# Quantised text-image transformer block with attention and a routed expert MLP

A Trainium2 kernel in raw Bass, and a series of changes to it. Each change is traced through the code, then its result is given.

The kernel runs eight groups of four sequences through token quantisation, layer norms, attention, and a gated MLP with one shared and three routed expert blocks. Each engine has its own instruction stream: the first and last groups are written out and the middle ones run in a `Fori` loop. Within a group, `among(s)` and `between(j)` interleave small tasks with the 13 attention steps and the 24 gate-up iterations, so that the down-projection of the previous group and the normalisation of the next one overlap the current group. Work passes through eight PSUM banks that several tasks reuse, and through small rotating SBUF buffers such as `th` and `hg`. Counting semaphores, most of them wrapped in `Count` with a fixed number of increments per group, order the hand-overs.

## The inputs

The reference program's inputs, by name, type and shape:

~~~text
x: float32 [32, 3, 84, 84]
x_txt: int32 [32, 128]
L0_tok_conv_w: float32 [192, 3, 16, 16]
L0_tok_conv_b: float32 [192]
L0_tok_pos_table: float32 [1024, 192]
L0_txt_weight: float32 [50257, 192]
L0_attn_Wq: float32 [192, 192]
L0_attn_bq: float32 [192]
L0_attn_Wk: float32 [192, 192]
L0_attn_bk: float32 [192]
L0_attn_Wv: float32 [192, 192]
L0_attn_bv: float32 [192]
L0_attn_alphas: float32 [12, 6]
L0_ffn_shared_gate: float32 [192, 384]
L0_ffn_shared_up: float32 [192, 384]
L0_ffn_shared_down: float32 [384, 192]
L0_ffn_routed_gate: float32 [3, 192, 384]
L0_ffn_routed_up: float32 [3, 192, 384]
L0_ffn_routed_down: float32 [3, 384, 192]
L0_ffn_router_w: float32 [192, 3]
L0_ffn_routing_bias: float32 [3]
~~~

## The kernel

This version passes the check below. Parts that the changes do not touch are left out, as marked.

~~~python
from contextlib import ExitStack
import concourse.bass as bass
from concourse import mybir
ALU = mybir.AluOpType
ACT = mybir.ActivationFunctionType
F32 = mybir.dt.float32
F32R = mybir.dt.float32r
BF16 = mybir.dt.bfloat16
I32 = mybir.dt.int32
AX = mybir.AxisListType.X
P = 128
B = 32
NB = 4
G = B // NB
TXT = 128
IMG = 25
S = TXT + IMG
PAD = 160
COLS = NB * PAD
T = NB + 1
D = 192
HEADS = 12
HD = D // HEADS
QUADS = HEADS // 4
KCONV = 6
QKC = 2 * D // P
E = 4
CH = 3
EC = E * CH
HALF = COLS // 2
NORD = 6
LEVELS = 1024.0
QMIN, QMAX = -127.0, 126.0
ROUND = 12582912.0
EPS = 1e-5
C_QK, C_V, C_R, C_GU = 0, 2 * D, 3 * D, 3 * D + 4
WCOLS = 3664
WPIECE = WCOLS // 8
PROD_Q = [0, 1, 0, 1, 2, 0]
PROD_K = [0, 1, 1, 0, 0, 2]
# ... lines 41 to 44 left out
    def __init__(self, handle, per):
        self.handle, self.per = handle, per
    def wait(self, eng, g, k=None):
        eng.wait_ge(self.handle, g * self.per + (self.per if k is None else k))
def build(nc, a):
    ctx = ExitStack()
    with ctx:
        def sb(name, shape, dt=F32):
            return ctx.enter_context(nc.sbuf_tensor(name, shape, dt))
        def sem(name):
            return ctx.enter_context(nc.semaphore(name))
        def count(name, per):
            return Count(sem(name), per)
        ps = ctx.enter_context(nc.psum_tensor("ps", [P, 8, 512], F32))
        w_hi = sb("w_hi", [P, 2, WCOLS], F32R)
        w_lo = sb("w_lo", [P, 2, WCOLS], F32R)
        w_down = sb("w_down", [P, EC, D])
        w_conv = sb("w_conv", [P, KCONV, D])
        ident = sb("ident", [P, P])
# ... lines 64 to 75 left out
        stats = sb("stats", [P, 2, T, 6])
        mv = sb("mv", [P, 2, T, 2])
        var_eps = sb("var_eps", [P, 2, T])
        rstd = sb("rstd", [P, 2, T])
# ... lines 80 to 82 left out
        x2t = sb("x2t", [P, 3, COLS], F32R)
        qk_parts = sb("qk_parts", [P, QKC, 3, COLS], BF16)
        q_stack = sb("q_stack", [P, HEADS, COLS], BF16)
        k_stack = sb("k_stack", [P, HEADS, COLS], BF16)
        v_txt = sb("v_txt", [P, NB, HEADS, 32])
        v_img = sb("v_img", [P, NB, QUADS, 32])
        pick = sb("pick", [P, NB, 32])
        mx = sb("mx", [P, P])
        NM = NB * HEADS + NB * QUADS
        neg_max = sb("neg_max", [NM, 2, P], BF16)
        hid = sb("hid", [P, EC, COLS])
        flat = hid[:].rearrange("p e c -> p (e c)")
        prob_t = [flat[:, i * 4 * S:(i + 1) * 4 * S].rearrange("p (h c) -> p h c", h=4) for i in range(2)]
        prob_i = [flat[:, (8 + i) * S:(9 + i) * S] for i in range(2)]
        pos_in = flat[:, 3700:3700 + D]
        CT0 = EC // 2 * COLS - NB * QUADS * P
        ctxt = flat[:, CT0:CT0 + NB * QUADS * P].rearrange("p (b t c) -> p b t c", b=NB, t=QUADS)
        w_stage = [flat[:, i * 2 * WPIECE:(i + 1) * 2 * WPIECE].rearrange("p (k c) -> p k c", k=2) for i in range(4)]
        qk_rest_txt = sb("qk_rest_txt", [P, NB, TXT])
        qk_rest_img = sb("qk_rest_img", [P, NB, IMG])
        ctxi = sb("ctxi", [P, QUADS, P])
        rsum = sb("rsum", [P, HEADS])
        th = sb("th", [P, 2, HALF])
        hg = sb("hg", [P, 2, HALF])
        rt = sb("rt", [P, 8, T, 3])
        logits = sb("logits", [4, T * P])
        alpha_t = flat[0:NORD, 4580:4580 + HEADS]
        cheb = flat[0:NORD, 4600:4600 + NORD * S]
        q_tab = flat[0:HEADS, 5600:5600 + 3 * NORD * PAD // 2].bitcast(BF16).rearrange("h (n c) -> h n c", c=PAD)
        q_tab_rest = h2[0:HEADS].rearrange("h t d -> h (t d)")[:, 0:NORD * S]
        w_loaded = [sem(f"w_loaded{i}") for i in range(4)]
        w_high, w_split = sem("w_high"), sem("w_split")
        small_loaded, late_loaded, down_loaded, consts_ready, tab_ready, tab_stored = (sem(n) for n in ("small_loaded", "late_loaded", "down_loaded", "consts_ready", "tab_ready", "tab_stored"))
        tab_loaded, tab_mm, tab_part, tables_in, k_tail_in, pos_ready = sem("tab_loaded"), sem("tab_mm"), sem("tab_part"), sem("tables_in"), sem("k_tail_in"), sem("pos_ready")
        ids_in, patches_in, emb_in = count("ids_in", 16), count("patches_in", 16), count("emb_in", 16 * NB)
        conv_done = count("conv_done", 1)
        quant, img_tokens = count("quant", 1), count("img_tokens", 1)
        q_a, q_b, clear_done, eps_ready, passed = count("q_a", 1), count("q_b", 1), sem("clear_done"), sem("eps_ready"), sem("passed")
        ln_stat, ln_mv, ln_eps, rstd_ready = ([count(f"{n}{k}", T) for k in (1, 2)] for n in ("ln_stat", "ln_mv", "ln_eps", "rstd_ready"))
        tok_kept, v_biased = count("tok_kept", 1), count("v_biased", 1)
        xn1_normed = count("xn1_normed", T)
        xn1_done, x1t_done, x1_high, x1_split = count("xn1_done", T), count("x1t_done", T), count("x1_high", T), count("x1_split", T)
        xn2_done, x2t_done, x2_high, x2_split = count("xn2_done", T), count("x2t_done", T), count("x2_high", T), count("x2_split", T)
        qk_done, qk_high, qk_sub, qk_mid, qk_low = (count(n, 2 * QKC) for n in ("qk_done", "qk_high", "qk_sub", "qk_mid", "qk_low"))
        nm_stored = count("nm_stored", 16 * 3)
        parts_stored, stacks_in = count("parts_stored", 16 * 4), count("stacks_in", 16 * 9)
        v_mm, v_all_done, v_txt_done, v_img_mm, v_img_done = count("v_mm", NB + 1), count("v_all_done", 1), count("v_txt_done", NB), count("v_img_mm", 1), count("v_img_done", 1)
# ... lines 130 to 133 left out
        ct_done, ct_recip, ct_norm, added = count("ct_done", T), count("ct_recip", T), count("ct_norm", T), count("added", T)
        r_copied, r_turned = count("r_copied", 1), count("r_turned", 1)
        r_mm, r_z, r_exp, r_step, gates_ready = count("r_mm", 1), count("r_z", 1), count("r_exp", 1), count("r_step", 8), count("gates_ready", 1)
        gu_done, tanh_done, hg_done, hid_done = count("gu_done", 4 * EC), count("tanh_done", 2 * EC), count("hg_done", 2 * EC), count("hid_done", 2 * EC)
        down_done, comb_done, out_stored = count("down_done", E * T), count("comb_done", E * T), count("out_stored", 16 * (1 + NB))
        parts_d = nc.dram_tensor("parts_scratch", (2, 3, D, COLS), BF16).ap()
        nm_d = nc.dram_tensor("neg_max_scratch", (2, NB, HEADS, S), BF16).ap()
        qtab_d = nc.dram_tensor("qtab_scratch", (3, NORD, HEADS, NB, PAD), BF16).ap()
        QK_BANK = [7, 6]
        GU_BANKS = [(0, 1), (3, 4), (2, 5)]
        V_BANK = [6, 4, 6, 3]
        CTX_BANK = [6, 6, 6, 6, 7]
        X2_BANK = [7, 7, 7, 7, 6]
        X1_BANK = [6, 7, 6, 7, 6]
        def between(j):
            return {0: [("ctx", 4)], 1: [("norm1", 2)], 2: [("x1", 0), ("norm1", 3)], 3: [("x1", 1), ("norm1", 4)], 4: [("x1", 2), ("norm2", 3)],
                    5: [("x1", 3), ("norm2", 4)], 6: [("x1", 4)], 7: [("x2", 3)], 8: [("x2", 4)],
                    9: [("qk", 0), ("qk", 1)], 10: [("qk", 2), ("qk", 3)], 11: [("qk", 4), ("qk", 5)],
                    13: [("router", 0)], 15: [("logits", 0), ("gates", 0)], 16: [("gates", 1)], 17: [("gates", 2)],
                    18: [("gates", 3)], 19: [("gates", 4)], 20: [("gates", 5)]}.get(j, [])
        NORMED_EARLY = 2
        def among(s):
            return {0: [("quant", 1)], 1: [("quant", 2)], 2: [("stat", 0), ("stat", 1)], 3: [("stat", 2), ("stat", 3)],
                    4: [("ctx", 0), ("stat", 4)], 5: [("mv", t) for t in range(T)],
                    6: [("norm2", 0)], 7: [("x2", 0), ("ctx", 1)], 8: [("norm1", 0)],
                    9: [("norm2", 1), ("norm1", 1)], 10: [("x2", 1), ("ctx", 2)],
                    12: [("norm2", 2), ("unit", E * T - 2), ("x2", 2), ("unit", E * T - 1), ("ctx", 3)]}.get(s, [])
        FIRST = 2 * T
        WITH_VALUES = FIRST + 4
        SLOT = [1, 2, 5, 9]
        def unit(u, tail=False):
            v = u % FIRST
            if u < FIRST:
                bank = 6 + v % 2
            elif tail:
                bank = 2 + v % 2
            else:
                bank = 2 if u < WITH_VALUES - 1 else 7 if u < WITH_VALUES + len(SLOT) else 5 if u == E * T - 2 else 2
            return v // 2, v % 2 + 2 * (u // FIRST), bank
        def unit_after(s):
            return [WITH_VALUES + i for i in range(len(SLOT)) if SLOT[i] == s]
        PV_BANK = [5, 2]
        out_g = a["out"].rearrange("(g b) s d -> g b s d", b=NB)
        def qk_source(i):
            if i % 2 == 0:
                return ps[:, QK_BANK[i % 2], 0:NB * TXT].rearrange("p (b c) -> p b c", b=NB)
            return ps[:, QK_BANK[i % 2], 0:NB * 32].rearrange("p (b c) -> p b c", b=NB)[:, :, 0:IMG]
        def qk_part(i, k):
            c = slice(0, TXT) if i % 2 == 0 else slice(TXT, S)
            return qk_parts[:, i // 2, k].rearrange("p (b c) -> p b c", b=NB)[:, :, c]
        def qk_rest_of(i):
            return qk_rest_txt[:] if i % 2 == 0 else qk_rest_img[:]
        def pass_waits(eng):
            eng.sem_inc(passed, 1)
        block = ctx.enter_context(nc.Block())
        @block.sync
        def _(sp):
# ... lines 191 to 198 left out
            SHARES = [(0, 0, P, 0, 0), (1, 0, D - P, 0, P), (1, D - P, P, 1, 0), (2, 0, P, 1, 2 * P - D)]
            def load_product(stack, qk, i, parts):
                sp.dma_start(stack[HD * i:HD * (i + len(parts))].rearrange("r h c -> r (h c)"),
                             parts_d[qk, parts[0]:parts[-1] + 1].rearrange("s (d h) c -> (s d) (h c)", d=HD)
                             ).then_inc(stacks_in.handle, 16)
# ... lines 204 to 236 left out
            def store_out(n):
                comb_done.wait(sp, n, FIRST + 2 * NB)
                pass_waits(sp)
                sp.dma_start(out_g[n, :, IMG:S, :].rearrange("b s d -> s b d"), h2[:, 0:NB, :]
                             ).then_inc(out_stored.handle, 16)
                comb_done.wait(sp, n)
                pass_waits(sp)
                for b in range(NB):
                    sp.dma_start(out_g[n, b, 0:IMG, :], h2[32 * b:32 * b + IMG, NB, :]
                                 ).then_inc(out_stored.handle, 16)
# ... lines 247 to 276 left out
            def group(g, first=False, left=2):
                load_neg_max(g)
                if left > 1:
                    load_tokens(g + 2)
                if not first:
                    store_out(g - 1)
                if left:
                    exchange(g + 1)
# ... lines 285 to 293 left out
        def _(pool):
# ... lines 295 to 309 left out
            def add_v_bias(n):
                tok_kept.wait(pool, n)
                nc.gpsimd.tensor_tensor(h1[:], h1[:], v_bias[:].unsqueeze(1).broadcast_to([P, T, D]), ALU.add
                                        ).then_inc(v_biased.handle, 1)
            def inv_std(n, k, t0, t1):
                ln_mv[k].wait(pool, n, t1)
                nc.gpsimd.tensor_tensor(var_eps[:, k, t0:t1], mv[:, k, t0:t1, 1], eps[:, t0:t1], ALU.add
                                        ).then_inc(ln_eps[k].handle, t1 - t0)
                ln_eps[k].wait(pool, n, t1)
                nc.gpsimd.tensor_tensor(rstd[:, k, t0:t1], var_eps[:, k, t0:t1], minus_half[:, t0:t1], ALU.pow
                                        ).then_inc(rstd_ready[k].handle, t1 - t0)
            def low_parts(n):
                for i in range(2 * QKC):
                    qk_mid.wait(pool, n, i + 1)
                    nc.gpsimd.tensor_tensor(qk_part(i, 2), qk_rest_of(i), qk_part(i, 1), ALU.subtract
                                            ).then_inc(qk_low.handle, 1)
# ... lines 326 to 329 left out
            def group(g, left=1):
                if left:
                    gather(g + 1)
                add_v_bias(g)
                inv_std(g, 1, 0, 1)
                if left:
                    inv_std(g + 1, 0, 0, T)
                inv_std(g, 1, 1, 2)
                inv_std(g, 1, 2, 3)
                inv_std(g, 1, 3, T)
                if left:
                    low_parts(g + 1)
# ... lines 342 to 346 left out
        def _(act):
            def high_x(n, t, done, high, xt, bank):
                done.wait(act, n, t + 1)
                nc.scalar.activation(xt[:, 0:2, P * t:P * (t + 1)],
                                     ps[:, bank, 0:2 * P].rearrange("p (k c) -> p k c", k=2), ACT.Copy
                                     ).then_inc(high.handle, 1)
            def twice(n, t):
                xn1_normed.wait(act, n, t + 1)
                nc.scalar.activation(xn[0][:, t, D:2 * P], xn[0][:, t, P:D], ACT.Copy).then_inc(xn1_done.handle, 1)
            def keep_tokens(n):
                if not (isinstance(n, int) and n == 0):
                    comb_done.wait(act, n - 1, FIRST - 1)
                quant.wait(act, n)
                img_tokens.wait(act, n)
                nc.scalar.activation(h1[:], tok[:], ACT.Copy).then_inc(tok_kept.handle, 1)
            def high_qk(n, i):
                if i == 0:
                    parts_stored.wait(act, n, 0)
                qk_done.wait(act, n, i + 1)
                nc.scalar.activation(qk_part(i, 0), qk_source(i), ACT.Identity, bias=qk_bias[:, i // 2:i // 2 + 1]
                                     ).then_inc(qk_high.handle, 1)
# ... lines 368 to 376 left out
            def copy_logits(g):
                r_mm.wait(act, g)
                nc.scalar.activation(logits[:, 0:NB * TXT], ps[0:4, 6, 0:NB * TXT], ACT.Copy)
                nc.scalar.activation(logits[:, NB * TXT:T * P], ps[0:4, 7, 0:P], ACT.Copy).then_inc(r_copied.handle, 1)
            def router_exp(g):
                r_z.wait(act, g)
                nc.scalar.activation(rt[:, 1], rt[:, 0], ACT.Exp, scale=-1.0).then_inc(r_exp.handle, 1)
            def tanh(g, j):
                gu_done.wait(act, g, 2 * j + 1)
                if j >= 2:
                    hg_done.wait(act, g, j - 1)
                nc.scalar.activation(th[:, j % 2], ps[:, GU_BANKS[j % 3][0], 0:HALF], ACT.Tanh, scale=0.5
                                     ).then_inc(tanh_done.handle, 1)
            def neg_high(g):
                mt_done.wait(act, g)
                nc.scalar.activation(neg_max[:, 0], ps[0:NM, 5, 0:P], ACT.Copy, scale=-1.0
                                     ).then_inc(nm_high.handle, 1)
            def high_weights(i):
                act.wait_ge(w_loaded[i % 4], 16 * (i // 4 + 1))
                nc.scalar.activation(w_hi[:, :, WPIECE * i:WPIECE * (i + 1)], w_stage[i % 4], ACT.Copy
                                     ).then_inc(w_high, 1)
# ... lines 398 to 409 left out
            def values(g, batches):
                for b in batches:
                    v_mm.wait(act, g, b + 2)
                    nc.scalar.activation(v_txt[:, b, :, 0:HD], ps[:, V_BANK[b], 0:D].rearrange("p (h d) -> p h d", d=HD), ACT.Copy
                                         ).then_inc(v_txt_done.handle, 1)
            def img_values(g):
                added.wait(act, g, 0)
                v_mm.wait(act, g, 1)
                nc.scalar.activation(v_all, ps[:, 7, 0:D], ACT.Copy).then_inc(v_all_done.handle, 1)
            def group(g, first=False, left=1):
                keep_tokens(g)
                img_values(g)
                values(g, [0, 1])
                neg_high(g)
                values(g, [2, 3])
                if first:
                    act.wait_ge(w_split, 8)
                for s in range(NB * QUADS + 1):
                    if s < NB * QUADS:
                        exps(g, s)
                    for what, t in among(s):
                        if what == "x2":
                            high_x(g, t, x2t_done, x2_high, x2t, X2_BANK[t])
                if left:
                    for t in range(NORMED_EARLY):
                        twice(g + 1, t)
                for j in range(2 * EC):
                    tanh(g, j)
                    for what, i in between(j - 1):
                        if what == "norm1" and left:
                            twice(g + 1, i)
                    for what, i in between(j):
                        if what == "x2":
                            high_x(g, i, x2t_done, x2_high, x2t, X2_BANK[i])
                        if what == "router":
                            copy_logits(g)
                        if what == "logits":
                            router_exp(g)
                        if what == "x1" and left:
                            high_x(g + 1, i, x1t_done, x1_high, x1t, X1_BANK[i])
                        if what == "qk" and left:
                            high_qk(g + 1, i)
            group(0, first=True)
            with act.Fori(1, G - 1) as g:
                group(g)
            group(G - 1, left=0)
        @block.vector
        def _(dve):
            v = nc.vector
            def quantise(n, step):
                e = tok[:, 0:NB]
                if step == 0:
                    emb_in.wait(dve, n)
                    v.tensor_scalar(e, e, LEVELS, QMIN, ALU.mult, ALU.max).then_inc(q_a.handle, 1)
                if step == 1:
                    q_a.wait(dve, n)
                    v.tensor_scalar(e, e, QMAX, ROUND, ALU.min, ALU.add).then_inc(q_b.handle, 1)
                if step == 2:
                    q_b.wait(dve, n)
                    v.tensor_scalar(e, e, ROUND, 1.0 / LEVELS, ALU.subtract, ALU.mult).then_inc(quant.handle, 1)
                if step == 3:
                    conv_done.wait(dve, n)
                    if not (isinstance(n, int) and n == 0):
                        tok_kept.wait(dve, n - 1)
                    v.tensor_tensor(tok[:, NB], ps[:, 4, 0:D], pos_bias[:], ALU.add).then_inc(img_tokens.handle, 1)
            def stat(n, k, t, src):
                v.bn_stats(stats[:, k, t], src[:, t]).then_inc(ln_stat[k].handle, 1)
            def mean_var(n, k, t):
                ln_stat[k].wait(dve, n, t + 1)
                pass_waits(dve)
                v.bn_aggr(mv[:, k, t], stats[:, k, t]).then_inc(ln_mv[k].handle, 1)
            def norm(n, k, t, src, done):
                rstd_ready[k].wait(dve, n, t + 1)
                if not (isinstance(n, int) and n == 0):
                    (x2t_done if k else x1t_done).wait(dve, n - 1, t + 1)
                m, r = mv[:, k, t, 0:1], rstd[:, k, t:t + 1]
                ins = v.tensor_scalar(xn[k][:, t, 0:D], src[:, t], m, r, ALU.subtract, ALU.mult)
                if k:
                    ins = v.tensor_scalar(xn[k][:, t, D:2 * P], src[:, t, P:D], m, r, ALU.subtract, ALU.mult)
                ins.then_inc(done.handle, 1)
            def split_x(n, t, high, split, xt, bank):
                high.wait(dve, n, t + 1)
                src, c = ps[:, bank, 0:2 * P], slice(P * t, P * (t + 1))
                v.tensor_tensor(xt[:, 2, c], src[:, 0:P], xt[:, 0, c].bitcast(F32), ALU.subtract)
                v.tensor_tensor(xt[64:P, 1, c], src[64:P, P:2 * P], xt[64:P, 1, c].bitcast(F32), ALU.subtract
                                ).then_inc(split.handle, 1)
            def split_qk(n, i):
                qk_high.wait(dve, n, i + 1)
                if i >= 2:
                    qk_low.wait(dve, n, i - 1)
                v.scalar_tensor_tensor(qk_rest_of(i), qk_source(i), qk_bias[:, i // 2:i // 2 + 1], qk_part(i, 0),
                                       ALU.add, ALU.subtract).then_inc(qk_sub.handle, 1)
                qk_sub.wait(dve, n, i + 1)
                v.tensor_copy(qk_part(i, 1), qk_rest_of(i)).then_inc(qk_mid.handle, 1)
            def values(g):
                v_img_mm.wait(dve, g)
                v.tensor_copy(v_img[:, :, :, 0:HD], ps[:, 7, 0:D].rearrange("p (b t d) -> p b t d", b=NB, d=HD)
                              ).then_inc(v_img_done.handle, 1)
# ... lines 508 to 515 left out
            def neg_low(g):
                nm_high.wait(dve, g)
                v.scalar_tensor_tensor(neg_max[:, 1], ps[0:NM, 5, 0:P], -1.0, neg_max[:, 0],
                                       ALU.mult, ALU.subtract).then_inc(nm_done.handle, 1)
            def copy_ctx(g, s):
                b, t, bank = s // QUADS, s % QUADS, PV_BANK[s % 2]
                pv_done.wait(dve, g, s + 1)
                v.tensor_copy(ctxt[:, b, t], ps[:, bank, 0:TXT])
                v.tensor_copy(ctxi[:, t, 32 * b:32 * b + IMG], ps[:, bank, TXT:S]).then_inc(pv_copied.handle, 1)
            def add_ctx(g, t):
# ... lines 526 to 529 left out
                v.tensor_tensor(ctx_n[:].rearrange("p (h d) -> p h d", d=HD), c[:, :, 0:HD],
                                rsum[:].unsqueeze(2).broadcast_to([P, HEADS, HD]), ALU.mult
                                ).then_inc(ct_norm.handle, 1)
                ct_norm.wait(dve, g, t + 1)
                if t == 0:
                    v_biased.wait(dve, g)
                v.tensor_tensor(h1[:, t], ctx_n[:], h1[:, t], ALU.add).then_inc(added.handle, 1)
                added.wait(dve, g, t + 1)
                stat(g, 1, t, h1)
                mean_var(g, 1, t)
            def gates(g, k):
                z, e, p, keep, w, tmp = rt[:, 0], rt[:, 1], rt[:, 2], rt[:, 3], rt[:, 4], rt[:, 5]
                if k == 0:
                    r_turned.wait(dve, g)
                    v.tensor_tensor(z, ps[:, 6, 0:4 * T].rearrange("p (t e) -> p t e", e=4)[:, :, 0:3], r_bias[:], ALU.add
                                    ).then_inc(r_z.handle, 1)
                if k == 1:
                    r_exp.wait(dve, g)
                    v.tensor_scalar(e, e, 1.0, None, ALU.add).then_inc(r_step.handle, 1)
                    r_step.wait(dve, g, 1)
                    v.reciprocal(p, e).then_inc(r_step.handle, 1)
                if k == 2:
                    r_step.wait(dve, g, 2)
                    v.tensor_tensor(tmp[:, :, 0], p[:, :, 0], p[:, :, 1], ALU.is_ge)
                    v.tensor_tensor(tmp[:, :, 1], p[:, :, 0], p[:, :, 2], ALU.is_ge)
                    v.tensor_tensor(tmp[:, :, 2], p[:, :, 1], p[:, :, 2], ALU.is_ge).then_inc(r_step.handle, 1)
                if k == 3:
                    r_step.wait(dve, g, 3)
                    v.tensor_tensor(keep[:, :, 0], tmp[:, :, 0], tmp[:, :, 1], ALU.max)
                    v.tensor_tensor(keep[:, :, 2], tmp[:, :, 1], tmp[:, :, 2], ALU.min)
                    v.tensor_scalar(rt[:, 6, :, 0], tmp[:, :, 0], -1.0, 1.0, ALU.mult, ALU.add).then_inc(r_step.handle, 1)
                    r_step.wait(dve, g, 4)
                    v.tensor_tensor(keep[:, :, 1], rt[:, 6, :, 0], tmp[:, :, 2], ALU.max)
                    v.tensor_scalar(keep[:, :, 2], keep[:, :, 2], -1.0, 1.0, ALU.mult, ALU.add).then_inc(r_step.handle, 1)
                if k == 4:
                    r_step.wait(dve, g, 5)
                    v.tensor_tensor(w, keep, p, ALU.mult).then_inc(r_step.handle, 1)
                    r_step.wait(dve, g, 6)
                    v.tensor_reduce(rt[:, 6, :, 1], w, AX, ALU.add).then_inc(r_step.handle, 1)
                if k == 5:
                    r_step.wait(dve, g, 7)
                    v.reciprocal(rt[:, 6, :, 2], rt[:, 6, :, 1]).then_inc(r_step.handle, 1)
                    r_step.wait(dve, g, 8)
                    v.scalar_tensor_tensor(rt[:, 7], w, 0.5, rt[:, 6, :, 2].unsqueeze(2).broadcast_to([P, T, 3]),
                                           ALU.mult, ALU.mult).then_inc(gates_ready.handle, 1)
            def hidden(g, j):
                hf, ec = j // EC, j % EC
                bg, bu = GU_BANKS[j % 3]
                tanh_done.wait(dve, g, j + 1)
                v.scalar_tensor_tensor(hg[:, j % 2], th[:, j % 2], 1.0, ps[:, bg, 0:HALF], ALU.add, ALU.mult
                                       ).then_inc(hg_done.handle, 1)
                hg_done.wait(dve, g, j + 1)
                gu_done.wait(dve, g, 2 * j + 2)
                v.tensor_tensor(hid[:, ec, HALF * hf:HALF * (hf + 1)], hg[:, j % 2], ps[:, bu, 0:HALF], ALU.mult
                                ).then_inc(hid_done.handle, 1)
            def combine(n, u, tail=False):
                t, e, bank = unit(u, tail)
                if u == 0:
                    out_stored.wait(dve, n, 0)
                down_done.wait(dve, n, u + 1)
                if e:
                    comb_done.wait(dve, n, u)
                v.scalar_tensor_tensor(h2[:, t], ps[:, bank, 0:D], rt[:, 7, t, e - 1:e] if e else 0.5,
                                       h2[:, t] if e else h1[:, t], ALU.mult, ALU.add).then_inc(comb_done.handle, 1)
            def low_weights(i):
                dve.wait_ge(w_high, i + 1)
                c = slice(WPIECE * i, WPIECE * (i + 1))
                v.tensor_tensor(w_lo[:, :, c], w_stage[i % 4], w_hi[:, :, c].bitcast(F32), ALU.subtract
                                ).then_inc(w_split, 1)
            v.memset(q_tab[:, :, S:PAD], 0.0)
            v.memset(q_stack[BIAS0:P].rearrange("p h (b c) -> p (h b) c", c=PAD)[:, :, S:PAD], 0.0)
            v.memset(qk_parts[:].rearrange("p t s (b c) -> p (t s b) c", c=PAD)[:, :, S:PAD], 0.0)
            dve.wait_ge(tab_mm, 1)
            tab = ps[0:HEADS, 6:8, 0:NORD * S // 2].rearrange("h k (n c) -> h k n c", c=S)
            part = [q_tab[:, NORD * i:NORD * (i + 1), 0:S].rearrange("h (k n) c -> h k n c", k=2) for i in range(3)]
            rest = q_tab_rest.rearrange("h (k n c) -> h k n c", k=2, c=S)
            v.tensor_copy(part[0], tab).then_inc(tab_part, 1)
# ... lines 607 to 612 left out
            dve.wait_ge(small_loaded, 16 * 5)
            v.tensor_tensor(pos_bias[:], pos_bias[:], pos_in, ALU.add).then_inc(pos_ready, 1)
            dve.wait_ge(pos_ready, 1)
            for k in range(4):
# ... lines 617 to 619 left out
            for t in range(T):
                stat(0, 0, t, tok)
            for t in range(T):
                mean_var(0, 0, t)
# ... lines 624 to 644 left out
            def group(g, first=False, left=1):
                if not first:
                    combine(g - 1, 0)
                for s in range(NB * QUADS):
                    maxima(g, s)
                    if not first and s < FIRST - 1:
                        combine(g - 1, s + 1)
                neg_low(g)
                values(g)
                if first:
                    for i in range(4, 8):
                        low_weights(i)
                for i in range(4):
                    if left and i == 2:
                        quantise(g + 1, 3)
                    if not first:
                        combine(g - 1, FIRST + i)
                if left:
                    quantise(g + 1, 0)
                def event(what, i):
                    if what == "ctx":
                        add_ctx(g, i)
                    if what == "norm2":
                        norm(g, 1, i, h1, xn2_done)
                    if what == "x2":
                        split_x(g, i, x2_high, x2_split, x2t, X2_BANK[i])
                    if what == "gates":
                        gates(g, i)
                    if what == "unit" and not first:
                        combine(g - 1, i)
                    if left:
                        if what == "quant":
                            quantise(g + 1, i)
                        if what == "stat":
                            if i == 0:
                                quant.wait(dve, g + 1)
                                img_tokens.wait(dve, g + 1)
                            stat(g + 1, 0, i, tok)
                        if what == "mv":
                            mean_var(g + 1, 0, i)
                        if what == "norm1":
                            norm(g + 1, 0, i, tok, xn1_normed)
                        if what == "x1":
                            split_x(g + 1, i, x1_high, x1_split, x1t, X1_BANK[i])
                        if what == "qk":
                            split_qk(g + 1, i)
                for s in range(NB * QUADS + 1):
                    if not first:
                        for u in unit_after(s):
                            combine(g - 1, u)
                    if s:
                        copy_ctx(g, s - 1)
                    for what, i in among(s):
                        event(what, i)
                for j in range(2 * EC):
                    hidden(g, j)
                    for what, i in between(j):
                        event(what, i)
            group(0, first=True)
            with dve.Fori(1, G - 1) as g:
                group(g)
            group(G - 1, left=0)
            for u in range(E * T):
                combine(G - 1, u, tail=True)
        @block.tensor
        def _(pe):
            mm = nc.tensor.matmul
            def split_mm(out, w, x, lhs_is_x):
                passes = ((w_hi, 0, 0), (w_hi, 0, 2), (w_lo, 0, 0), (w_hi, 1, 1), (w_lo, 1, 1))
                for i, (wt, wk, xk) in enumerate(passes):
                    l, r = wt[:, wk, w], x(xk)
                    if lhs_is_x:
                        l, r = r, l
                    ins = mm(out, l, r, start=(i == 0), stop=(i == 4))
                return ins
            def conv(n):
                patches_in.wait(pe, n)
                for c in range(KCONV):
                    ins = mm(ps[:, 4, 0:D], patches[:, c], w_conv[:, c], start=(c == 0), stop=(c == KCONV - 1))
                ins.then_inc(conv_done.handle, 1)
            def turn(n, t, x, xn_done, done, bank):
                xn_done.wait(pe, n, t + 1)
                nc.tensor.transpose(ps[:, bank, 0:P], x[:, t, 0:P], ident[:])
                nc.tensor.transpose(ps[:, bank, P:2 * P], x[:, t, P:2 * P], ident[:]).then_inc(done.handle, 1)
            def turn_x1(n, t):
                if t >= 2:
                    x1_split.wait(pe, n, t - 1)
                turn(n, t, xn[0], xn1_done, x1t_done, X1_BANK[t])
# ... lines 733 to 739 left out
            def values_all(g):
                img = slice(NB * TXT, T * P)
                split_mm(ps[:, 7, 0:D], slice(C_V, C_V + D), lambda k: x1t[:, k, img], True).then_inc(v_mm.handle, 1)
            def values(g, b):
                if b == 2:
                    v_txt_done.wait(pe, g, 1)
                split_mm(ps[:, V_BANK[b], 0:D], slice(C_V, C_V + D), lambda k: x1t[:, k, P * b:P * (b + 1)], True
                         ).then_inc(v_mm.handle, 1)
# ... lines 748 to 765 left out
            def scores_by_query(g, s):
                if s >= 2:
                    max_done.wait(pe, g, s - 1)
                scores(q_stack, k_stack, slice(0, MAX0), s // QUADS, s % QUADS, 2 * (s % 2), s1_done)
            def scores_by_key(g, s):
                if s % QUADS == 0:
                    nm_in[s // QUADS].wait(pe, g)
                if s >= 2:
                    exp_done.wait(pe, g, s - 1)
                scores(k_stack, q_stack, slice(0, P), s // QUADS, s % QUADS, 3 * (s % 2), s2_done)
# ... lines 776 to 779 left out
                if s >= 2:
                    pv_copied.wait(pe, g, s - 1)
                for i in range(4):
                    mm(ps[32 * i:32 * i + 32, bank, 0:S], v_txt[:, b, 4 * t + i], prob_t[s % 2][:, i],
                       start=True, stop=False)
                for i in range(4):
                    q = slice(32 * i, 32 * i + 32)
                    ins = mm(ps[q, bank, 0:S], v_img[q, b, t], prob_i[s % 2][q], start=False, stop=True)
                ins.then_inc(pv_done.handle, 1)
            def turn_ctx(g, t):
                pv_copied.wait(pe, g, QUADS * min(t + 1, NB))
                if t == NB:
                    x2_split.wait(pe, g, 3)
                elif t:
                    added.wait(pe, g, t)
                for k in range(QUADS):
                    src = ctxt[:, t, k] if t < NB else ctxi[:, k]
                    ins = nc.tensor.transpose(ps[:, CTX_BANK[t], P * k:P * (k + 1)], src, ident[:])
                ins.then_inc(ct_done.handle, 1)
            def turn_x2(g, t, first, left):
                if 0 < t < 3:
                    x2_split.wait(pe, g, t)
                if t < 3 and not first:
                    comb_done.wait(pe, g - 1, WITH_VALUES + len([s for s in SLOT if s < [7, 10, 12][t]]))
                if t >= 3 and left:
                    x1_split.wait(pe, g + 1, t + 1)
                turn(g, t, xn[1], xn2_done, x2t_done, X2_BANK[t])
            def router(g, left):
                x2_split.wait(pe, g)
                if left:
                    qk_sub.wait(pe, g + 1)
                for bank, c in ((6, slice(0, NB * TXT)), (7, slice(NB * TXT, T * P))):
                    ins = split_mm(ps[0:4, bank, 0:c.stop - c.start], slice(C_R, C_R + 4), lambda k: x2t[:, k, c], False)
                ins.then_inc(r_mm.handle, 1)
            def turn_logits(g):
                r_copied.wait(pe, g)
                pass_waits(pe)
                for t in range(T):
                    ins = nc.tensor.transpose(ps[:, 6, 4 * t:4 * t + 4], logits[:, P * t:P * (t + 1)], ident[0:4, 0:4])
                ins.then_inc(r_turned.handle, 1)
            def gate_up(g, j):
                hf, ec = j // EC, j % EC
                if j == 0:
                    x2_split.wait(pe, g, 3)
                if j == EC:
                    x2_split.wait(pe, g)
                if j >= 3:
                    hid_done.wait(pe, g, j - 2)
                for k in range(2):
                    c = C_GU + 2 * P * ec + P * k
                    split_mm(ps[:, GU_BANKS[j % 3][k], 0:HALF], slice(c, c + P),
                             lambda x: x2t[:, x, HALF * hf:HALF * (hf + 1)], False).then_inc(gu_done.handle, 1)
            def down(n, u, tail=False):
                t, e, bank = unit(u, tail)
                if u == 0:
                    hid_done.wait(pe, n, EC + EC // 2)
                if u == FIRST:
                    hid_done.wait(pe, n)
                if u >= 2:
                    comb_done.wait(pe, n, u if u > FIRST and u != WITH_VALUES - 1 and not tail else u - 1)
                for c in range(CH):
                    ins = mm(ps[:, bank, 0:D], hid[:, CH * e + c, P * t:P * (t + 1)], w_down[:, CH * e + c],
                             start=(c == 0), stop=(c == CH - 1))
                ins.then_inc(down_done.handle, 1)
# ... lines 844 to 859 left out
            def group(g, first=False, left=1):
                if not first:
# ... lines 862 to 864 left out
                    down(g - 1, 1)
                    hid_done.wait(pe, g - 1)
                stacks_in.wait(pe, g)
                for s in range(NB * QUADS):
# ... lines 869 to 873 left out
                    if not first and s == 10:
                        comb_done.wait(pe, g - 1, FIRST)
                    if s == 10:
                        values_all(g)
# ... lines 878 to 896 left out
                v_txt_done.wait(pe, g)
                def event(what, i):
                    if what == "ctx":
                        turn_ctx(g, i)
                    if what == "x2":
                        turn_x2(g, i, first, left)
                    if what == "router":
                        router(g, left)
                    if what == "logits":
                        turn_logits(g)
                    if what == "unit" and not first:
                        pv_copied.wait(pe, g, NB * QUADS - (i < E * T - 1))
                        down(g - 1, i)
                    if left:
                        if what == "x1":
                            if i < 2:
                                added.wait(pe, g, i + 4)
                            turn_x1(g + 1, i)
                        if what == "qk":
                            if i == 0:
                                x1_split.wait(pe, g + 1)
                            if i < 2:
                                x2_split.wait(pe, g, i + 4)
                            qk(g + 1, i)
                for s in range(NB * QUADS + 1):
# ... lines 922 to 928 left out
                    if s == 2 and not first:
                        comb_done.wait(pe, g - 1, WITH_VALUES)
                    if s:
                        context(g, s - 1)
                    for what, i in among(s):
                        event(what, i)
                if first:
                    pe.wait_ge(w_split, 8)
                    pe.wait_ge(down_loaded, 16)
                for j in range(2 * EC):
                    if j == 2 and not first:
                        comb_done.wait(pe, g - 1)
                    gate_up(g, j)
                    for what, i in between(j):
                        event(what, i)
            group(0, first=True)
            with pe.Fori(1, G - 1) as g:
# ... lines 946 to 949 left out
def chebyshev_tables():
    import numpy as np
    def orders(x):
        t = [np.ones_like(x), x]
        while len(t) < NORD:
            t.append(2 * x * t[-1] - t[-2])
        return np.stack(t)
# ... lines 957 to 965 left out
def kernel(**inputs):
# ... lines 967 to 1032 left out
    aps = {k: nc.dram_tensor("in_" + k, x.shape, mybir.dt.from_np(x.dtype), kind="ExternalInput").ap() for k, x in arrays.items()}
    aps["out"] = nc.dram_tensor("out", (B, S, D), F32, kind="ExternalOutput").ap()
# ... lines 1035 to 1038 left out
~~~

## The check

Each version is built for the chip and then run in the instruction-level simulator with its race detector on. The run must end, and the outputs must be finite and agree with the reference within bounds. A version can fail by a data race (a PSUM bank conflict among them), a semaphore race, a deadlock, NaN or inf, wrong values, a read of memory that it has not written, or a refusal by the build. The simulator fills memory that was never written with NaN and refuses most reads of bytes that still belong to an earlier tile.

## Change 1, to the kernel above

~~~diff
--- before.py
+++ after.py
@@ -160,7 +160,7 @@
                     12: [("norm2", 2), ("unit", E * T - 2), ("x2", 2), ("unit", E * T - 1), ("ctx", 3)]}.get(s, [])
         FIRST = 2 * T
         WITH_VALUES = FIRST + 4
-        SLOT = [1, 2, 5, 9]
+        SLOT = [1, 3, 5, 9]
         def unit(u, tail=False):
             v = u % FIRST
             if u < FIRST:
~~~

The second entry of `SLOT` goes from 2 to 3, so unit `WITH_VALUES + 1` of the previous group is placed one step later. Two things are to be checked: whether each `comb_done` wait on the tensor engine is met by combines the vector engine can reach under the new placement, and whether bank 7 is read by each `combine` before the next `down` or `turn_x2` writes it.

Ahead of the step loop the vector engine issues `combine(g - 1, 0)`, nine more in the `maxima` loop, and four as `FIRST + i`, which makes 14. Inside the loop `unit_after(s)` gives unit 14 at step 1, 15 at step 3, 16 at step 5 and 17 at step 9. The tensor engine's wait at `s == 2` asks for `WITH_VALUES`, which is 14. `turn_x2` counts `SLOT` entries below 7, 10 and 12, which are 3, 4 and 4, so it asks for 17, 18 and 18 at steps 7, 10 and 12. Level 17 comes from step 5 and level 18 from step 9, so each is supplied by earlier vector steps.

Units 13 to 17 all use bank 7. For units 14 to 17 `down` waits for `comb_done` at u, and `combine` of these units waits for the same level, so level u means units 0 to u - 1 have been read. `down` of unit 16 therefore follows the read of unit 15, now at step 3. `turn_x2` at 17 follows unit 16, and at 18 it follows unit 17. Unit 17 keeps step 9, so its place after tile 0 of `turn_x2` is as in the passing kernel. No write to bank 7 that the change moves precedes the read it must follow.

Verdict: it passes the check.

Result: the version passed the check.

## Change 2, to the kernel above

~~~diff
--- before.py
+++ after.py
@@ -103,7 +103,7 @@
         ctxi = sb("ctxi", [P, QUADS, P])
         rsum = sb("rsum", [P, HEADS])
         th = sb("th", [P, 2, HALF])
-        hg = sb("hg", [P, 2, HALF])
+        hg = sb("hg", [P, 3, HALF])
         rt = sb("rt", [P, 8, T, 3])
         logits = sb("logits", [4, T * P])
         alpha_t = flat[0:NORD, 4580:4580 + HEADS]
@@ -572,15 +572,17 @@
                     r_step.wait(dve, g, 8)
                     v.scalar_tensor_tensor(rt[:, 7], w, 0.5, rt[:, 6, :, 2].unsqueeze(2).broadcast_to([P, T, 3]),
                                            ALU.mult, ALU.mult).then_inc(gates_ready.handle, 1)
+            def gated(g, j):
+                if j >= 3:
+                    hid_done.wait(dve, g, j - 2)
+                tanh_done.wait(dve, g, j + 1)
+                v.scalar_tensor_tensor(hg[:, j % 3], th[:, j % 2], 1.0, ps[:, GU_BANKS[j % 3][0], 0:HALF], ALU.add, ALU.mult
+                                       ).then_inc(hg_done.handle, 1)
             def hidden(g, j):
                 hf, ec = j // EC, j % EC
-                bg, bu = GU_BANKS[j % 3]
-                tanh_done.wait(dve, g, j + 1)
-                v.scalar_tensor_tensor(hg[:, j % 2], th[:, j % 2], 1.0, ps[:, bg, 0:HALF], ALU.add, ALU.mult
-                                       ).then_inc(hg_done.handle, 1)
                 hg_done.wait(dve, g, j + 1)
                 gu_done.wait(dve, g, 2 * j + 2)
-                v.tensor_tensor(hid[:, ec, HALF * hf:HALF * (hf + 1)], hg[:, j % 2], ps[:, bu, 0:HALF], ALU.mult
+                v.tensor_tensor(hid[:, ec, HALF * hf:HALF * (hf + 1)], hg[:, j % 3], ps[:, GU_BANKS[j % 3][1], 0:HALF], ALU.mult
                                 ).then_inc(hid_done.handle, 1)
             def combine(n, u, tail=False):
                 t, e, bank = unit(u, tail)
@@ -696,10 +698,13 @@
                         copy_ctx(g, s - 1)
                     for what, i in among(s):
                         event(what, i)
-                for j in range(2 * EC):
-                    hidden(g, j)
-                    for what, i in between(j):
-                        event(what, i)
+                for j in range(2 * EC + 1):
+                    if j < 2 * EC:
+                        gated(g, j)
+                    if j:
+                        hidden(g, j - 1)
+                        for what, i in between(j - 1):
+                            event(what, i)
             group(0, first=True)
             with dve.Fori(1, G - 1) as g:
                 group(g)
~~~

The change splits `hidden` into `gated` and `hidden`, runs `gated` one iteration ahead, and gives `hg` three buffers with a `hid_done` wait. Two things are to be checked: whether each `hg` buffer has been read by `hidden` before `gated` rewrites it, and whether everything ACT and PE need before `tanh(g, j)`, including `r_z` for `router_exp`, is issued by the vector engine before `gated(g, j)`.

`gated(g, j)` writes `hg[:, j % 3]`, last read by `hidden(g, j - 3)`, which raises `hid_done` to j - 2. For j of 3 or more, `hid_done.wait(dve, g, j - 2)` asks for exactly that level. For j below 3 the readers belong to the previous group, where `down` at `u == FIRST` waits for all of `hid_done` and `combine` waits for that `down`. Every buffer is read before it is rewritten.

In iteration j the vector engine issues `gated(g, j)`, `hidden(g, j - 1)` and then the events of `between(j - 1)`. `between(15)` holds `("gates", 0)`, so `gates(g, 0)`, which posts `r_z`, stands behind `gated(g, 16)`. On ACT the same `between(15)` places `router_exp(g)` after `tanh(g, 15)` and ahead of `tanh(g, 16)`.

The circle closes in the first group. `gated(g, 16)` waits for the 17th `tanh_done`; `tanh(g, 16)` waits behind `router_exp`; `router_exp` waits for `r_z`; `gates(g, 0)` waits behind `gated(g, 16)`. `hidden(g, 15)` is stuck there too, so `gate_up(g, 18)` finds `hid_done` at 15 instead of 16.

Verdict: it deadlocks.

Result: the version deadlocked.

~~~text
DeadlockException: Deadlock detected!
simulate(): machine quiescent with 42 timeline(s) still parked — deadlock:
  core 0 I-170: parked on SemWait { wait: SyncWait { sync_type: semaphore, id: 164, ant_name: Some("nm_high"), wait_mode: sem_ge_reg, wait_value: None, wait_reg: Some("SP_tmp_167") }, receive_overhead_ns: 0 }
  core 0 I-1761: parked on SemWait { wait: SyncWait { sync_type: semaphore, id: 186, ant_name: Some("tanh_done"), wait_mode: sem_ge_imm, wait_value: Some(17), wait_reg: None }, receive_overhead_ns: 7 }
  core 0 I-1763: parked on DeviceAcquire { device: Engine { engine: DVE, component: WAIT_STAGE }, role: OTHER, parts: DeviceParts { mask: 65535, mode: 0 } }
  core 0 I-3795: parked on DeviceAcquire { device: Engine { engine: PE, component: WAIT_STAGE }, role: OTHER, parts: DeviceParts { mask: 65535, mode: 0 } }
[cut]
~~~

## Change 3, on top of change 1

~~~diff
--- before.py
+++ after.py
@@ -103,7 +103,7 @@
         ctxi = sb("ctxi", [P, QUADS, P])
         rsum = sb("rsum", [P, HEADS])
         th = sb("th", [P, 2, HALF])
-        hg = sb("hg", [P, 2, HALF])
+        hg = sb("hg", [P, 3, HALF])
         rt = sb("rt", [P, 8, T, 3])
         logits = sb("logits", [4, T * P])
         alpha_t = flat[0:NORD, 4580:4580 + HEADS]
@@ -154,9 +154,9 @@
         NORMED_EARLY = 2
         def among(s):
             return {0: [("quant", 1)], 1: [("quant", 2)], 2: [("stat", 0), ("stat", 1)], 3: [("stat", 2), ("stat", 3)],
-                    4: [("ctx", 0), ("stat", 4)], 5: [("mv", t) for t in range(T)],
-                    6: [("norm2", 0)], 7: [("x2", 0), ("ctx", 1)], 8: [("norm1", 0)],
-                    9: [("norm2", 1), ("norm1", 1)], 10: [("x2", 1), ("ctx", 2)],
+                    4: [("ctx", 0)], 5: [("stat", 4)], 6: [("norm2", 0)] + [("mv", t) for t in range(T)],
+                    7: [("x2", 0), ("ctx", 1)], 8: [("norm1", 0)],
+                    9: [("norm2", 1), ("norm1", 1)], 10: [("ctx", 2)], 11: [("x2", 1)],
                     12: [("norm2", 2), ("unit", E * T - 2), ("x2", 2), ("unit", E * T - 1), ("ctx", 3)]}.get(s, [])
         FIRST = 2 * T
         WITH_VALUES = FIRST + 4
@@ -800,7 +800,7 @@
                 if 0 < t < 3:
                     x2_split.wait(pe, g, t)
                 if t < 3 and not first:
-                    comb_done.wait(pe, g - 1, WITH_VALUES + len([s for s in SLOT if s < [7, 10, 12][t]]))
+                    comb_done.wait(pe, g - 1, WITH_VALUES + len([s for s in SLOT if s < [7, 11, 12][t]]))
                 if t >= 3 and left:
                     x1_split.wait(pe, g + 1, t + 1)
                 turn(g, t, xn[1], xn2_done, x2t_done, X2_BANK[t])
~~~

The change gives `hg` a third buffer, moves `("stat", 4)`, the `mv` events and `("x2", 1)` one step later in `among`, and raises a bound in `turn_x2` to 11. Two things are to be checked: whether `turn_x2` for tile 1 finds bank 7 free of unread units at step 11, and whether the moved statistics precede every `rstd_ready` wait that depends on them through `inv_std`.

Bank 7 serves units 13 to 17. With `SLOT` at 1, 3, 5 and 9, unit 17 is the 18th `combine`, issued at vector step 9. The bound 11 counts four entries, as 10 did, so `turn_x2` for tile 1 waits for level 18. It also waits for `x2_split` at 1, posted by the step 7 `split_x` that reads tile 0 out of bank 7, and for `xn2_done` at 2, from `norm2` at step 9. All three precede step 11. Tile 2 at step 12 waits for `x2_split` at 2, posted by the `split_x` of step 11. The bank is free each time.

`("stat", 4)` at step 5 precedes the five `mv` events of step 6. In step 6 `norm2` 0 comes first and, of the pool calls, needs only `inv_std(g, 1, 0, 1)`, which the pool queue holds ahead of `inv_std(g + 1, 0, 0, T)` and which `add_ctx` of step 4 feeds. The latter needs `ln_mv[0]` at 5, complete in step 6; `norm1` 0 uses its result at step 8. `norm2` 1 at step 9 uses the next pool call, fed by `add_ctx` of step 7. None of these waits needs a later vector instruction, and `hidden` still indexes `j % 2`, inside three buffers.

Verdict: it passes the check.

Result: the version passed the check.
